# A change to a kernel

A Trainium2 kernel in raw Bass. Each change is traced through the code before it is run; then its result is given, and at the end why.

## The inputs

The reference program's inputs, by name, type and shape:

~~~text
x: float32 [16, 256, 320]
ctx_2048: float32 [16, 256, 512]
fside_S_0: float32 [256]
L0_xattn_Wq: float32 [320, 320]
L0_xattn_Wk: float32 [512, 320]
L0_xattn_Wv: float32 [512, 320]
L0_xattn_Wk_ip: float32 [512, 320]
L0_xattn_Wv_ip: float32 [512, 320]
L0_xattn_Wout: float32 [320, 320]
L0_xattn_bout: float32 [320]
L1_xattn_W_q: float32 [320, 320]
L1_xattn_W_k: float32 [512, 320]
L1_xattn_W_v: float32 [512, 320]
L1_xattn_W_k_ip: float32 [512, 320]
L1_xattn_W_v_ip: float32 [512, 320]
L1_xattn_W_out: float32 [320, 320]
L1_xattn_b_out: float32 [320]
~~~

## The kernel

This version passes the check below. Parts that the changes do not touch are left out, as marked.

~~~python
from contextlib import ExitStack
import concourse.bass as bass
from concourse import mybir
F32 = mybir.dt.float32
F32R = mybir.dt.float32r
BF16 = mybir.dt.bfloat16
ALU = mybir.AluOpType
ACT = mybir.ActivationFunctionType
AX = mybir.AxisListType
B, S, C, CD, H, D = 16, 256, 320, 512, 20, 16
T = 256
HG = 4
NGRP = H // HG
SLOT = 32
CK, CC = 112, (0, 112, 208)
TWICE = 3 * CK - C
MT = [(0, 112), (112, 112), (224, 96)]
OF_GROUP = ((0,), (0, 1), (1,), (1, 2), (2,))
KC = CD // 128
Q_PARTS = (0, 1, 0)
K_PARTS = (0, 0, 1)
KQ, KM = 65, 65
STACKS = 2 * len(Q_PARTS)
LEAD = 11
SCALE = float(D) ** -0.5
EPS = 1e-12
NP = 8
T0, T1 = -2 * H, B * H + 3 * H
def due(t, off):
    b, r = divmod(t - off, H)
    return b + 1 if r == 0 and 0 <= b + 1 < B else None
def due_group(t, off):
    g, r = divmod(t - off, HG)
    return g if r == 0 and 0 <= g < B * NGRP else None
class Ring:
    def __init__(self, banks):
        self.banks, self.freed, self.bank = banks, [], {}
    def take(self, key, freed):
        n = len(self.freed)
        self.freed.append(freed)
        self.bank[key] = self.banks[n % len(self.banks)]
        return self.bank[key], self.freed[n - len(self.banks)] if n >= len(self.banks) else None
def product(e, out, pairs):
    for n, (lhs, rhs) in enumerate(pairs):
        ins = e.matmul(out, lhs, rhs, start=(n == 0), stop=(n == len(pairs) - 1))
    return ins
def product3(e, out, lhs, rhs, cut_l, cut_r, chunks):
    return product(e, out, [(cut_l(lhs[i], c), cut_r(rhs[j], c)) for c in range(chunks) for i, j in ((0, 0), (1, 0), (0, 1))])
def semaphores(nc, ctx, tag, names):
    return {n: ctx.enter_context(nc.semaphore(tag + n)) for n in names.split()}
def whole(w_dr):
    return w_dr.rearrange("(k p) n -> p k n", p=128)
def stage(flat, n0, k):
    return flat[:, n0:n0 + k * C].rearrange("p (k n) -> p k n", n=C)
def layer0(nc, ctx, a, parts_h, x1, x1_t):
    NT, NI, NG, NV = 77, T - 77, 2, D + 1
    TRK = KM + 2 * NG
    AT = dict(q=(-9, -5, -1), k=(-8, -4, 0), spill=(-7, -3, 1), x_in=-22, xts=-14, c_in=-15, cts=-1, tl=2, norm=3, g0=3, tpt=4,
              sem=6, v=(10, 14, 18), xb_in=50, num=44, xb=54, hst=48, htl=49, om=(64, 67), y=(65, 68), yt=(70, 71), out=69, out_t=73)
    def sb(name, shape, dt=F32):
        return ctx.enter_context(nc.sbuf_tensor(name + "_0", shape, dt))
    def pair(name, shape):
        return sb(name + "H", shape, F32R), sb(name + "L", shape, F32R)
    def bank(name):
        return ctx.enter_context(nc.psum_tensor(name + "_0", [128, 512], F32))
    WQ, WO = pair("WQ", [128, 3, C]), pair("WO", [128, 3, C])
    WK, WKI = sb("WK", [128, KC, C]), sb("WKI", [128, KC, C])
    WV, WVI = pair("WV", [128, KC, C]), pair("WVI", [128, KC, C])
    BIAS, IDENT, MASK = sb("BIAS", [128, C]), sb("IDENT", [128, 128]), sb("MASK", [128, 2])
    XT, XTS = sb("XT", [128, 3, S]), pair("XTS", [128, 3, S])
    CT, CTS = sb("CT", [128, KC, T]), pair("CTS", [128, KC, T])
    QKF, PARTS = sb("QKF", [128, 3, 2 * S]), sb("PARTS", [128, 3, 2, 2 * S], F32R)
    QS, KS, SEL = sb("QS", [TRK, H, S], F32R), sb("KS", [TRK, H, T], F32R), sb("SEL", [2 * NG, T])
    MX, NH = sb("MX", [128, 2, 2, 8]), sb("NH", [8, 2, 2, S], F32R)
    P, TA, PVS = sb("P", [128, NP, 2 * S]), sb("TA", [128, 2, 2 * S]), sb("PVS", [128, 2 * S])
    ON = sb("ON", [128, 2, 2, 2, H * NV])
    HS, HT, Y, YT, XB = sb("HS", [128, 2, C]), pair("HT", [128, 3, S]), sb("Y", [128, 2, C]), sb("YT", [128, 3, S]), sb("XB", [128, 2, C])
    R1 = sb("R1", [128, 2, 2, H])
    VA, VB = sb("VA", [NT, 2, H, SLOT]), sb("VB", [128, 2, 2, H, SLOT])
    IPONE, G0 = sb("IPONE", [128, H]), sb("G0", [NT, T])
    TPM, TP, TPT = sb("TPM", [128, 4, 2]), sb("TP", [128, 2, NT]), sb("TPT", [NT, S])
    SN, ST, TMP = sb("SN", [128, 2, 2, NI]), sb("ST", [128, 2, 2 * S]), sb("TMP", [128, 2, 2, NI])
    NAT = [bank(f"NAT{k}") for k in range(2)]
    TR = [bank(f"TR{k}") for k in range(2)]
    PV = bank("PV")
# ... lines 86 to 93 left out
    FILLS = 6
# ... lines 95 to 230 left out
            b = due(t, AT["sem"])
# ... lines 232 to 355 left out
            b = due(t, AT["sem"])
# ... lines 357 to 384 left out
        e.tensor_tensor(WQ[1][0:CK, :, :], q_raw[0:CK, :, :], WQ[0][0:CK, :, :].bitcast(F32), ALU.subtract).then_inc(q["w_lo"], 1)
        e.wait_ge(q["w_hi"], 2)
        e.tensor_tensor(WV[1][:, :, :], v_raw, WV[0][:, :, :].bitcast(F32), ALU.subtract).then_inc(q["w_lo"], 1)
        e.wait_ge(q["w_hi"], 3)
        e.tensor_tensor(WVI[1][:, :, :], vi_raw, WVI[0][:, :, :].bitcast(F32), ALU.subtract).then_inc(q["w_lo"], 1)
        e.wait_ge(q["w_hi"], 4)
        e.tensor_tensor(WO[1][0:CK, :, :], o_raw[0:CK, :, :], WO[0][0:CK, :, :].bitcast(F32), ALU.subtract).then_inc(q["w_lo"], 1)
# ... lines 392 to 397 left out
        e.tensor_copy(VB[:, :, 0, :, D], IPONE[:, :].unsqueeze(1).broadcast_to([128, 2, H])).then_inc(q["fill"], 1)
# ... lines 399 to 429 left out
                e.scalar_tensor_tensor(NH[0:8, g % 2, 1, :], ring.bank["mxt", g][0:8, 0:S], -1.0, NH[0:8, g % 2, 0, :].bitcast(F32),
                                       ALU.mult, ALU.subtract).then_inc(q["nm"], 1)
# ... lines 432 to 459 left out
                    e.tensor_tensor(Y[:, i, :], ring.bank["om", b, i][:, 0:C], XB[:, i, :], ALU.add).then_inc(q["y"], 1)
# ... lines 461 to 521 left out
    def _(e):
        def load_x(b):
            for c, c0 in enumerate(CC):
                e.dma_start(XT[0:CK, c, :], a["x_t"][b, c0:c0 + CK, :]).then_inc(q["x_in"], 16)
        def load_ctx(b):
            e.dma_start(CT[:, :, :], a["ctx_t"][b].rearrange("(k q) t -> q k t", q=128)).then_inc(q["c_in"], 16)
        def spill(b, m):
            m0, mn = MT[m]
            e.wait_ge(q["qk_lo"], 3 * b + m + 1)
            for i in range(2):
                e.dma_start(parts_h[b % 2, i, :, m0:m0 + mn, :].rearrange("j r t -> r j t"),
                            PARTS[0:mn, m, :, i * S:(i + 1) * S].bitcast(F32)).then_inc(q[f"spilled{m}"], 16)
        def stack(b, hg):
            h0, h1 = HG * hg, HG * hg + HG
            for r in range(len(Q_PARTS)):
                for i, dst, parts, n in ((0, QS, Q_PARTS, S), (1, KS, K_PARTS, T)):
                    e.dma_start(dst[16 * r:16 * r + 16, h0:h1, 0:n].bitcast(F32),
                                parts_h[b % 2, i, parts[r], D * h0:D * h1, 0:n].rearrange("(h d) t -> d h t", d=D)).then_inc(q[f"stack{hg}"], 16)
# ... lines 540 to 560 left out
        for t in range(T0, T1):
            g = due_group(t, HG - LEAD + 1)
            if g is not None:
                b, hg = divmod(g, NGRP)
                e.wait_ge(q["nm"], g + 1)
                for part in range(2):
                    for grp in range(NG):
# ... lines 568 to 571 left out
            if g is not None:
# ... lines 573 to 575 left out
                if b:
                    e.wait_ge(q["tr"], HG * (g - NGRP) + HG)
                stack(b, hg)
            for m, off in enumerate(AT["spill"]):
# ... lines 580 to 593 left out
                e.dma_start(x1[b].rearrange("(a q) c -> q a c", q=128), Y[:, :, :]).then_inc(q["store"], 16)
            b = due(t, AT["out_t"])
            if b is not None:
                e.wait_ge(q["yts"], 2 * b + 2)
                for c, c0 in enumerate(CC):
                    e.dma_start(x1_t[b, c0 + TWICE * (c // 2):c0 + CK, :], YT[TWICE * (c // 2):CK, c, :]).then_inc(q["store_t"], 16)
            b = due(t, AT["x_in"])
            if b is not None and b > 1:
                e.wait_ge(q["xt_lo"], 3 * b)
                load_x(b)
            b = due(t, AT["c_in"])
            if b:
                e.wait_ge(q["ct_lo"], b)
                e.wait_ge(q["g0"], b)
                load_ctx(b)
        e.wait_ge(q["store"], 16 * B)
        e.wait_ge(q["store_t"], 48 * B)
        for hg in range(NGRP):
            e.wait_ge(q[f"stack{hg}"], 16 * STACKS * B)
def layer1(nc, ctx, a, parts_h, vall, x1, x1_t, out):
    NT, NI, NV = T - 4, 4, D + 6
    N2 = NT - 128
    TRK = KM + 2
    AT = dict(q=(-3, 1, 5), k=(-2, 2, 6), spill=(-1, 3, 7), x_in=-22, xts=-12, c_in=-18, cts=-6, gr=(4, 8), v=(10, 12), kbd=12, scm=14,
              vip_in=20, vip=26, cmb=46, root=(46, 47, 48, 49), sem=(50, 51, 52), fu=53, tx=(54, 55, 56), ptt=56, ipm=59, hst=62, om=(69, 73), out=75,
              xb_in=59, xb=63)
    ONCE = -12
    NS, NZ, NIP = 4, 5, B * NI
    def sb(name, shape, dt=F32):
        return ctx.enter_context(nc.sbuf_tensor(name + "_1", shape, dt))
    def pair(name, shape):
        return sb(name + "H", shape, F32R), sb(name + "L", shape, F32R)
    def bank(name):
        return ctx.enter_context(nc.psum_tensor(name + "_1", [128, 512], F32))
    WQ, WO = pair("WQ", [128, 3, C]), pair("WO", [128, 3, C])
    WK, WV = pair("WK", [128, KC, C]), pair("WV", [128, KC, C])
    BIAS, IDENT, MASK = sb("BIAS", [128, C]), sb("IDENT", [128, 128]), sb("MASK", [128, 2])
    XT, XTS = sb("XT", [128, 3, S]), pair("XTS", [128, 3, S])
    CT, CTS = sb("CT", [128, KC, T]), pair("CTS", [128, KC, T])
    QKF, PARTS = sb("QKF", [128, 3, 2 * S]), sb("PARTS", [128, 3, 2, 2 * S], F32R)
    QS, KS = sb("QS", [TRK, H, S], F32R), sb("KS", [TRK, H, T], F32R)
    MX, NH = sb("MX", [128, 2, 2, 8]), sb("NH", [4, 2, 2, S], F32R)
    P, PVS = sb("P", [128, NP, 2 * S]), sb("PVS", [128, S])
    PH, PM = sb("PH", [128, NS, 2 * S], F32R), sb("PM", [128, 2, 2 * S])
    ZP = sb("ZP", [128, NZ, 2 * S])
    GH, GL = sb("GH", [128, 2, 3, 128], F32R), sb("GL", [128, 2, 3, 128], F32R)
    E21, ONES, HALF = sb("E21", [128, SLOT]), sb("ONES", [128, 128]), sb("HALF", [128, NIP])
    ON = sb("ON", [128, 2, 2, H * NV])
    HS, HT, XB = sb("HS", [128, 2, C]), pair("HT", [128, 3, S]), sb("XB", [128, 2, C])
    RZ = sb("RZ", [128, 2, H])
    VB = sb("VB", [128, 2, 2, H, SLOT])
    KIP, RN = sb("KIP", [128, 3, NIP]), sb("RN", [128, 2, NIP])
    KMASK, KBD = sb("KMASK", [128, 8, 4]), sb("KBD", [128, 3, 8, 4])
    VMASK, VIP, SC = sb("VMASK", [80, C]), sb("VIP", [80, 2, C]), sb("SC", [128, 2, 2, 80])
    NRM, FU, FM, PT = sb("NRM", [128, 4, 2, H]), sb("FU", [128, 5, 2, 80]), sb("FM", [128, 4, 2, H]), sb("PT", [80, S])
    NAT = [bank(f"NAT{k}") for k in range(2)]
    TR = [bank(f"TR{k}") for k in range(2)]
    PV, GP = bank("PV"), bank("GP")
    ring = Ring([bank(f"MISC{k}") for k in range(2)])
    q = semaphores(nc, ctx, "s1_", "w_q w_k w_v w_rest w_sel sel x_in c_in xn_in spilled0 spilled1 spilled2 stack0 stack1 stack2 stack3 "
                   "stack4 mrow0 mrow1 store fill clear clear_q w_hi w_lo xt_hi xt_lo ct_hi ct_lo qk qk_f qk_hi qk_lo gr vc gh gl w_ip once once_s once_q rn "
                   "vall_out vip_in kbd scm sc vip vm v nat mx mxt nh nm tr exp ph pm gp zp pm_q pv pvs ont on cmb nrm fu fexp tx "
                   "ptt pt ipm hs hst ht_hi ht_lo om y xb")
    flat = P[:, :, :].rearrange("p r n -> p (r n)")
    q_raw, k_raw, v_raw = stage(flat, 0, 3), stage(flat, 3 * C, KC), stage(flat, (3 + KC) * C, KC)
    o_raw = stage(PM[:, :, :].rearrange("p r n -> p (r n)"), 0, 3)
    ki_raw = stage(ON[:, :, :, :].rearrange("p b a n -> p (b a n)"), 0, KC)
    vi_raw = stage(ZP[:, :, :].rearrange("p r n -> p (r n)"), 0, KC)
    once = XB[:, :, :].rearrange("p a n -> p (a n)")
    CIP, SQ = (once[:, n * KC * NIP:(n + 1) * KC * NIP].rearrange("p (k n) -> p k n", n=NIP) for n in range(2))
    VALL = HS[0:NIP, 0, :]
    rows = PV[0:4, S:2 * S]
    SEL = VIP[0:2, 0, 0:T]
    FILLS = 10
    block = ctx.enter_context(nc.Block())
    def heads_of(b):
        return ON[:, b % 2, :, :].rearrange("p a (h s) -> p a h s", s=NV)
    @block.tensor
    def _(e):
        for t in range(T0, T1):
            s = t + LEAD
            if 0 <= s < B * H:
                b, h = divmod(s, H)
                if s == 0:
                    e.wait_ge(q["w_rest"], 8 * 16)
                    e.wait_ge(q["sel"], 16)
                    e.wait_ge(q["fill"], FILLS)
                if h % HG == 0:
                    e.wait_ge(q[f"stack{h // HG}"], 16 * STACKS * (b + 1))
                if s >= 2:
                    e.wait_ge(q["mx"], s - 1)
                for i in range(2):
                    ins = e.matmul(NAT[s % 2][:, i * T:(i + 1) * T], QS[0:KQ, h, i * 128:(i + 1) * 128],
                                   KS[0:KQ, h, :], start=True, stop=True)
                ins.then_inc(q["nat"], 1)
            g = due_group(t, HG - LEAD + 1)
            if g is not None:
                if g:
                    e.wait_ge(q["nm"], g)
                if g >= 4:
                    e.wait_ge(q["pvs"], g - 3)
                e.wait_ge(q["mx"], HG * g + HG)
                for i in range(2):
                    ins = e.transpose(rows[:, i * 128:(i + 1) * 128], MX[:, g % 2, i, 0:4], IDENT[:, :])
                ins.then_inc(q["mxt"], 1)
            s = t
            if 0 <= s < B * H:
# ... lines 701 to 703 left out
                if s >= 2:
                    e.wait_ge(q["exp"], s - 1)
                for i in range(2):
                    ins = e.matmul(TR[s % 2][:, i * S:(i + 1) * S], KS[0:TRK, h, i * 128:(i + 1) * 128],
                                   QS[0:TRK, h, :], start=True, stop=True)
                ins.then_inc(q["tr"], 1)
            s = t - 2
            if 0 <= s < B * H:
                b, h = divmod(s, H)
                p, k = b % 2, s % NS
                if h == 0:
                    e.wait_ge(q["gl"], 3 * (b + 1))
                e.wait_ge(q["ph"], s + 1)
                if s:
                    e.wait_ge(q["zp"], s)
                p0, p1 = PH[:, k, 0:S], PH[0:N2, k, S:2 * S]
                product(e, GP[:, 0:S], [(GH[:, p, 0, :], p0), (GL[:, p, 0, :], p0)])
                product(e, GP[:, S:2 * S], [(GH[:, p, 1, :], p0), (GL[:, p, 1, :], p0), (GH[0:N2, p, 2, :], p1),
                                            (GL[0:N2, p, 2, :], p1)]).then_inc(q["gp"], 1)
            g = due_group(t, HG + 2)
            if g is not None:
                b, hg = divmod(g, NGRP)
                heads = [(j, HG * hg + j, (HG * g + j) % NP) for j in range(HG)]
                if hg == 0:
                    e.wait_ge(q["v"], 2 * (b + 1))
                    e.wait_ge(q["vc"], 2 * (b + 1))
                e.wait_ge(q["exp"], HG * g + HG)
                if g:
                    e.wait_ge(q["pvs"], g)
                e.wait_ge(q["nm"], min(g + 4, B * NGRP))
                e.wait_ge(q["zp"], HG * g + HG)
                for i in range(2):
                    for j, h, r in heads:
                        e.matmul(PV[SLOT * j:SLOT * (j + 1), 0:S], VB[:, b % 2, i, h, :], P[:, r, i * S:(i + 1) * S],
                                 start=i == 0, stop=False)
                for i in range(2):
                    for j, h, r in heads:
                        ins = e.matmul(PV[SLOT * j:SLOT * (j + 1), 0:S], E21[:, :], ZP[:, (HG * g + j) % NZ, i * S:(i + 1) * S],
                                       start=False, stop=i == 1)
                ins.then_inc(q["pv"], 1)
            for m, off in enumerate(AT["k"]):
                b = due(t, off)
# ... lines 746 to 797 left out
            for m, off in enumerate(AT["q"]):
                b = due(t, off)
                if b is not None:
# ... lines 801 to 804 left out
                    if m == 0:
                        if b == 0:
                            e.wait_ge(q["w_lo"], 1)
                        e.wait_ge(q["xt_lo"], 3 * (b + 1))
                    product3(e, k[0:mn, 0:S], WQ, XTS, lambda w, c: w[0:CK, c, m0:m0 + mn], lambda x, c: x[0:CK, c, :], 3)
# ... lines 810 to 819 left out
            for n, off in enumerate(AT["v"]):
                b = due(t, off)
                if b is not None:
# ... lines 823 to 825 left out
                    if b == 0 and n == 0:
                        e.wait_ge(q["w_lo"], 3)
                    product3(e, k[0:w_n, 0:C], CTS, WV, lambda x, c: x[:, c, t0:t0 + w_n], lambda y, c: y[:, c, :], KC).then_inc(q["vm"], 1)
            b = due(t, AT["scm"])
            if b is not None:
                k, free = ring.take(("scm", b), (q["sc"], b + 1))
                e.wait_ge(*free)
                e.wait_ge(q["kbd"], 2 * (b + 1))
                e.wait_ge(q["qk_f"], 3 * (b + 1))
                for i in range(2):
                    for m, (_, mn) in enumerate(MT):
                        w = mn // 4
                        ins = e.matmul(k[:, i * 80 + m * 28:i * 80 + m * 28 + w], QKF[0:mn, m, i * 128:(i + 1) * 128],
                                       KBD[0:mn, m, 0:w // 4, :], start=True, stop=True)
                ins.then_inc(q["scm"], 1)
            if t == ONCE:
                k, free = ring.take("kip", (q["once_s"], 2))
# ... lines 843 to 852 left out
                e.wait_ge(q["once_q"], 1)
                e.wait_ge(q["fill"], FILLS)
                product(e, k[:, 0:NIP], [(ONES[:, :], SQ[:, c, :]) for c in range(KC)]).then_inc(q["once"], 1)
    @block.scalar
    def _(e):
# ... lines 858 to 863 left out
        e.wait_ge(q["w_k"], 16)
        e.copy(WK[0][:, :, :], k_raw).then_inc(q["w_hi"], 1)
        e.wait_ge(q["w_v"], 16)
        e.copy(WV[0][:, :, :], v_raw).then_inc(q["w_hi"], 1)
        e.wait_ge(q["w_rest"], 8 * 16)
        e.copy(WO[0][0:CK, :, :], o_raw[0:CK, :, :]).then_inc(q["w_hi"], 1)
        for t in range(T0, T1):
            g = due_group(t, HG - LEAD + 1)
            if g is not None:
                if g >= 2:
                    e.wait_ge(q[f"mrow{g % 2}"], 32 * (g // 2))
                e.wait_ge(q["mxt"], g + 1)
                e.mul(NH[0:4, g % 2, 0, :], rows, -1.0).then_inc(q["nh"], 1)
            s = t
            if 0 <= s < B * H:
                if s >= NP and s % HG == 0:
                    e.wait_ge(q["pv"], (s - NP) // HG + 1)
                if s == 0:
                    e.wait_ge(q["w_lo"], 4)
                e.wait_ge(q["tr"], s + 1)
                e.activation(P[:, s % NP, :], TR[s % 2][:, :], ACT.Exp, scale=SCALE).then_inc(q["exp"], 1)
                if s >= NS:
                    e.wait_ge(q["gp"], s - NS + 1)
                e.wait_ge(q["exp"], s + 1)
                e.mul(PH[:, s % NS, :], P[:, s % NP, :], 0.5).then_inc(q["ph"], 1)
            g = due_group(t, HG + 2)
            if g is not None:
                if g:
                    e.wait_ge(q["ont"], g)
                e.wait_ge(q["pv"], g + 1)
                e.copy(PVS[:, :], PV[:, 0:S]).then_inc(q["pvs"], 1)
            for m, off in enumerate(AT["k"]):
                b = due(t, off)
                if b is not None:
                    mn, k = MT[m][1], ring.bank["qk", b, m]
                    if b and m == 0:
                        e.wait_ge(q["qk_lo"], 3 * b)
                        e.wait_ge(q["scm"], b)
                    if b:
                        e.wait_ge(q[f"spilled{m}"], 32 * b)
                    e.wait_ge(q["qk"], 3 * b + m + 1)
                    e.copy(QKF[0:mn, m, 0:S + NT], k[0:mn, 0:S + NT]).then_inc(q["qk_f"], 1)
                    e.copy(PARTS[0:mn, m, 0, 0:S + NT], k[0:mn, 0:S + NT]).then_inc(q["qk_hi"], 1)
            g = due_group(t, HG + 5)
            if g is not None:
                b, hg = divmod(g, NGRP)
                if b >= 2 and hg == 0:
                    e.wait_ge(q["hs"], 2 * (b - 1))
                e.wait_ge(q["ont"], g + 1)
                e.copy(ON[:, b % 2, :, :].rearrange("p a (h s) -> p a h s", s=NV)[:, :, HG * hg:HG * hg + HG, :],
                       ring.bank["on", g][:, 0:256].rearrange("p (v h s) -> p v h s", v=2, s=SLOT)[:, :, :, 0:NV]).then_inc(q["on"], 1)
            b = due(t, AT["fu"])
            if b is not None:
                if b:
                    e.wait_ge(q["fu"], 10 * b)
                e.wait_ge(q["fu"], 10 * b + 5)
                e.activation(FU[:, 4, :, :], FU[:, 3, :, :], ACT.Exp).then_inc(q["fexp"], 1)
            b = due(t, AT["ptt"])
            if b is not None:
                if b:
                    e.wait_ge(q["ipm"], 2 * b)
                e.wait_ge(q["ptt"], b + 1)
                e.copy(PT[:, :], ring.bank["ptt", b][0:80, 0:S]).then_inc(q["pt"], 1)
            b = due(t, AT["hst"])
            if b is not None:
                if b:
                    e.wait_ge(q["om"], 2 * b)
                for i in range(2):
                    e.wait_ge(q["hst"], 2 * b + i + 1)
                    e.copy(HT[0][0:CK, :, i * 128:(i + 1) * 128],
                           ring.bank["hst", b, i][0:CK, 0:384].rearrange("p (c q) -> p c q", c=3)).then_inc(q["ht_hi"], 1)
            for c in range(3):
                b = due(t, AT["xts"] + c)
# ... lines 937 to 941 left out
            for n, off in enumerate(AT["gr"]):
                b = due(t, off)
                if b is not None:
                    k, p = ring.bank["gr", b, n], b % 2
                    w_n, c0 = ((128, NT), (N2, N2))[n]
                    if n == 0:
                        if b == 0:
                            e.wait_ge(q["fill"], FILLS)
                        if b >= 2:
                            e.wait_ge(q["pv"], NGRP * (b - 1))
                            e.wait_ge(q["gp"], H * (b - 1))
                    e.wait_ge(q["gr"], 2 * b + n + 1)
                    e.copy(VB[0:w_n, p, n, :, D + 1:D + 5], k[0:w_n, c0:c0 + 4].unsqueeze(1).broadcast_to([w_n, H, 4])).then_inc(q["vc"], 1)
                    if n == 0:
                        e.copy(GH[:, p, 0, :], k[:, 0:128]).then_inc(q["gh"], 1)
                        e.mul(GH[:, p, 1, 0:N2], k[:, 128:NT], 2.0).then_inc(q["gh"], 1)
                    else:
                        e.copy(GH[0:N2, p, 2, 0:N2], k[0:N2, 0:N2]).then_inc(q["gh"], 1)
            for n, off in enumerate(AT["v"]):
                b = due(t, off)
                if b is not None:
                    w_n = (128, N2)[n]
                    e.wait_ge(q["vm"], 2 * b + n + 1)
                    e.copy(VB[0:w_n, b % 2, n, :, 0:D], ring.bank["v", b, n][0:w_n, 0:C].rearrange("p (h d) -> p h d", d=D)).then_inc(q["v"], 1)
            b = due(t, AT["cts"])
            if b is not None:
                if b:
                    e.wait_ge(q["vm"], 2 * b)
                e.wait_ge(q["c_in"], 16 * (b + 1))
                e.copy(CTS[0][:, :, :], CT[:, :, :]).then_inc(q["ct_hi"], 1)
# ... lines 972 to 977 left out
                e.copy(VALL, ring.bank["vall"][0:NIP, 0:C]).then_inc(q["once_s"], 1)
    @block.vector
    def _(e):
        e.memset(KS[0:32, :, NT:T].bitcast(F32), 0.0).then_inc(q["clear"], 1)
        e.memset(KS[32:64, :, :].bitcast(F32), 0.0).then_inc(q["clear"], 1)
        e.memset(KS[64:65, :, :].bitcast(F32), 0.0).then_inc(q["clear"], 1)
        e.memset(q_raw[0:TWICE, 2, :], 0.0).then_inc(q["clear"], 1)
        e.memset(o_raw[0:TWICE, 2, :], 0.0).then_inc(q["clear"], 1)
        e.wait_ge(q["w_hi"], 1)
        e.tensor_tensor(WQ[1][0:CK, :, :], q_raw[0:CK, :, :], WQ[0][0:CK, :, :].bitcast(F32), ALU.subtract).then_inc(q["w_lo"], 1)
        e.wait_ge(q["w_hi"], 2)
        e.tensor_tensor(WK[1][:, :, :], k_raw, WK[0][:, :, :].bitcast(F32), ALU.subtract).then_inc(q["w_lo"], 1)
        e.wait_ge(q["w_hi"], 3)
        e.tensor_tensor(WV[1][:, :, :], v_raw, WV[0][:, :, :].bitcast(F32), ALU.subtract).then_inc(q["w_lo"], 1)
        e.wait_ge(q["w_hi"], 4)
        e.tensor_tensor(WO[1][0:CK, :, :], o_raw[0:CK, :, :], WO[0][0:CK, :, :].bitcast(F32), ALU.subtract).then_inc(q["w_lo"], 1)
        e.memset(VB[:, :, :, :, :], 0.0).then_inc(q["fill"], 1)
        e.memset(GH[:, :, :, :].bitcast(F32), 0.0).then_inc(q["fill"], 1)
        e.memset(GL[:, :, :, :].bitcast(F32), 0.0).then_inc(q["fill"], 1)
        e.memset(E21[:, :], 0.0).then_inc(q["fill"], 1)
        e.memset(ONES[:, :], 1.0).then_inc(q["fill"], 1)
        e.memset(HALF[:, :], 0.5).then_inc(q["fill"], 1)
        e.memset(KBD[:, :, :, :], 0.0).then_inc(q["fill"], 1)
        e.wait_ge(q["fill"], 7)
        e.memset(E21[:, 21:22], 4.0).then_inc(q["fill"], 1)
        e.memset(VB[:, :, 0, :, D:D + 1], 1.0).then_inc(q["fill"], 1)
        e.memset(VB[0:N2, :, 1, :, D:D + 1], 1.0).then_inc(q["fill"], 1)
        for t in range(T0, T1):
            s = t + LEAD
            if 0 <= s < B * H:
                b, h = divmod(s, H)
                g, j, k = s // HG, h % HG, s % 2
                if j == 0 and g >= 2:
                    e.wait_ge(q["mxt"], g - 1)
                e.wait_ge(q["nat"], s + 1)
                e.tensor_reduce(MX[:, g % 2, :, j], NAT[k][:, :].rearrange("p (a t) -> p a t", a=2)[:, :, 0:NT], AX.X,
                                ALU.max).then_inc(q["mx"], 1)
            s = t - 2
            if 0 <= s < B * H:
                if s >= NZ:
                    e.wait_ge(q["pv"], (s - NZ) // HG + 1)
                e.wait_ge(q["pm"], s + 1)
                e.wait_ge(q["pm_q"], s + 1)
                e.wait_ge(q["gp"], s + 1)
                if s == 0:
                    e.wait_ge(q["once"], 2)
                e.tensor_tensor(ZP[:, s % NZ, :], GP[:, :], PM[:, s % 2, :], ALU.mult).then_inc(q["zp"], 1)
            s = t - 1
            if 0 <= s < B * H:
                if s >= 2:
                    e.wait_ge(q["zp"], s - 1)
                e.wait_ge(q["ph"], s + 1)
                e.tensor_tensor(PM[:, s % 2, 0:S], P[:, s % NP, 0:S], PH[:, s % NS, 0:S].bitcast(F32), ALU.subtract).then_inc(q["pm"], 1)
            g = due_group(t, HG - LEAD + 1)
            if g is not None:
                e.wait_ge(q["nh"], g + 1)
                e.scalar_tensor_tensor(NH[0:4, g % 2, 1, :], rows, -1.0, NH[0:4, g % 2, 0, :].bitcast(F32), ALU.mult, ALU.subtract).then_inc(q["nm"], 1)
            b = due(t, AT["cmb"])
            if b is not None:
                if b:
                    e.wait_ge(q["tx"], b)
                    e.wait_ge(q["nrm"], 4 * b)
                e.wait_ge(q["on"], NGRP * (b + 1))
                e.reciprocal(RZ[:, :, :], heads_of(b)[:, :, :, D]).then_inc(q["cmb"], 1)
                e.tensor_scalar(NRM[:, 0, :, :], heads_of(b)[:, :, :, D + 5], 0.0, None, ALU.max).then_inc(q["cmb"], 1)
            F = [FU[:, k, :, :].rearrange("p a (h n) -> p a h n", n=4) for k in range(5)]
            b = due(t, AT["sem"][0])
            if b is not None:
                e.wait_ge(q["nrm"], 4 * b + 4)
                e.wait_ge(q["cmb"], 6 * b + 2)
                e.tensor_tensor(NRM[:, 2, :, :], NRM[:, 1, :, :], RZ[:, :, :], ALU.mult).then_inc(q["cmb"], 1)
                e.wait_ge(q["cmb"], 6 * b + 3)
                e.tensor_scalar(NRM[:, 2, :, :], NRM[:, 2, :, :], EPS, None, ALU.max).then_inc(q["cmb"], 1)
                e.wait_ge(q["cmb"], 6 * b + 4)
                e.reciprocal(NRM[:, 3, :, :], NRM[:, 2, :, :]).then_inc(q["cmb"], 1)
                e.wait_ge(q["cmb"], 6 * b + 5)
                e.scalar_tensor_tensor(NRM[:, 3, :, :], NRM[:, 3, :, :], 0.5, RZ[:, :, :], ALU.mult, ALU.mult).then_inc(q["cmb"], 1)
            b = due(t, AT["sem"][1])
            if b is not None:
                e.wait_ge(q["cmb"], 6 * b + 6)
                e.tensor_tensor(F[0], heads_of(b)[:, :, :, D + 1:D + 5], NRM[:, 3, :, :].unsqueeze(3).broadcast_to([128, 2, H, 4]),
                                ALU.mult).then_inc(q["fu"], 1)
                if b == 0:
                    e.wait_ge(q["rn"], 3)
                if b:
                    e.wait_ge(q["ptt"], b)
                e.wait_ge(q["fu"], 10 * b + 1)
                e.tensor_tensor(FU[:, 1, :, :].rearrange("p a (h n) -> p (a h) n", n=4), FU[:, 0, :, :].rearrange("p a (h n) -> p (a h) n", n=4),
                                RN[:, 1, NI * b:NI * b + NI].unsqueeze(1).broadcast_to([128, 2 * H, 4]), ALU.mult).then_inc(q["fu"], 1)
            b = due(t, AT["sem"][2])
            if b is not None:
                e.wait_ge(q["sc"], b + 1)
                e.wait_ge(q["fu"], 10 * b + 2)
                e.tensor_tensor(FU[:, 2, :, :], FU[:, 1, :, :], SC[:, b % 2, :, :], ALU.add).then_inc(q["fu"], 1)
                e.wait_ge(q["fu"], 10 * b + 3)
                e.tensor_reduce(FM[:, 0, :, :], F[2], AX.X, ALU.max).then_inc(q["fu"], 1)
                if b:
                    e.wait_ge(q["fexp"], b)
                e.wait_ge(q["fu"], 10 * b + 4)
                e.tensor_tensor(F[3], F[2], FM[:, 0, :, :].unsqueeze(3).broadcast_to([128, 2, H, 4]), ALU.subtract).then_inc(q["fu"], 1)
            b = due(t, AT["tx"][0])
            if b is not None:
                e.wait_ge(q["fexp"], b + 1)
                e.tensor_reduce(FM[:, 1, :, :], F[4], AX.X, ALU.add).then_inc(q["fu"], 1)
                e.wait_ge(q["fu"], 10 * b + 6)
                e.reciprocal(FM[:, 2, :, :], FM[:, 1, :, :]).then_inc(q["fu"], 1)
                e.wait_ge(q["fu"], 10 * b + 7)
                for i in range(2):
                    e.tensor_scalar(FM[:, 3, i, :], FM[:, 2, i, :], MASK[:, i:i + 1], None, ALU.mult).then_inc(q["fu"], 1)
            b = due(t, AT["tx"][1])
            if b is not None:
                e.wait_ge(q["fu"], 10 * b + 9)
                e.tensor_tensor(F[1], F[4], FM[:, 3, :, :].unsqueeze(3).broadcast_to([128, 2, H, 4]), ALU.mult).then_inc(q["fu"], 1)
            b = due(t, AT["tx"][2])
            if b is not None:
                if b:
                    e.wait_ge(q["hst"], 2 * b)
                e.tensor_tensor(HS[:, :, :].rearrange("p a (h d) -> p a h d", d=D), heads_of(b)[:, :, :, 0:D],
                                RZ[:, :, :].unsqueeze(3).broadcast_to([128, 2, H, D]), ALU.mult).then_inc(q["tx"], 1)
            b = due(t, AT["ipm"])
            if b is not None:
                e.wait_ge(q["tx"], b + 1)
                for i in range(2):
                    e.wait_ge(q["ipm"], 2 * b + i + 1)
                    e.tensor_tensor(HS[:, i, :], HS[:, i, :], ring.bank["ipm", b, i][:, 0:C], ALU.add).then_inc(q["hs"], 1)
            b = due(t, AT["hst"])
            if b is not None:
                if b:
                    e.wait_ge(q["om"], 2 * b)
                for i in range(2):
                    e.wait_ge(q["ht_hi"], 2 * b + i + 1)
                    e.tensor_tensor(HT[1][0:CK, :, i * 128:(i + 1) * 128],
                                    ring.bank["hst", b, i][0:CK, 0:384].rearrange("p (c q) -> p c q", c=3),
                                    HT[0][0:CK, :, i * 128:(i + 1) * 128].bitcast(F32), ALU.subtract).then_inc(q["ht_lo"], 1)
            for i, off in enumerate(AT["om"]):
                b = due(t, off)
                if b is not None:
                    if i == 0:
                        e.wait_ge(q["xb"], b + 1)
                    e.wait_ge(q["om"], 2 * b + i + 1)
                    e.tensor_tensor(XB[:, i, :], ring.bank["om", b, i][:, 0:C], XB[:, i, :], ALU.add).then_inc(q["y"], 1)
            for n, off in enumerate(AT["gr"]):
                b = due(t, off)
                if b is not None:
                    k, p = ring.bank["gr", b, n], b % 2
                    if n == 0 and b >= 2:
                        e.wait_ge(q["gp"], H * (b - 1))
                    e.wait_ge(q["gh"], 3 * b + (2, 3)[n])
                    if n == 0:
                        e.tensor_tensor(GL[:, p, 0, :], k[:, 0:128], GH[:, p, 0, :].bitcast(F32), ALU.subtract).then_inc(q["gl"], 1)
                        e.scalar_tensor_tensor(GL[:, p, 1, 0:N2], k[:, 128:NT], 2.0, GH[:, p, 1, 0:N2].bitcast(F32), ALU.mult,
                                               ALU.subtract).then_inc(q["gl"], 1)
                    else:
                        e.tensor_tensor(GL[0:N2, p, 2, 0:N2], k[0:N2, 0:N2], GH[0:N2, p, 2, 0:N2].bitcast(F32), ALU.subtract).then_inc(q["gl"], 1)
            b = due(t, AT["kbd"])
            if b is not None:
                if b == 0:
                    e.wait_ge(q["once_s"], 2)
                if b:
                    e.wait_ge(q["scm"], b)
                own = KIP[:, :, NI * b:NI * b + NI]
                e.tensor_tensor(KBD[0:112, 0:2, :, :], KMASK[0:112, :, :].unsqueeze(1).broadcast_to([112, 2, 8, 4]),
                                own[0:112, 0:2, :].unsqueeze(2).broadcast_to([112, 2, 8, 4]), ALU.mult).then_inc(q["kbd"], 1)
                e.tensor_tensor(KBD[0:96, 2, :, :], KMASK[0:96, :, :], own[0:96, 2, :].unsqueeze(1).broadcast_to([96, 8, 4]),
                                ALU.mult).then_inc(q["kbd"], 1)
            b = due(t, AT["scm"])
            if b is not None:
                e.wait_ge(q["scm"], b + 1)
                e.tensor_scalar(SC[:, b % 2, :, :], ring.bank["scm", b][:, 0:160].rearrange("p (a n) -> p a n", a=2), SCALE, None,
                                ALU.mult).then_inc(q["sc"], 1)
            if t == ONCE:
                e.wait_ge(q["once"], 3)
                e.tensor_copy(RN[:, 0, :], ring.bank["rnm"][:, 0:NIP]).then_inc(q["rn"], 1)
            if t == ONCE + 1:
                e.wait_ge(q["once_q"], 2)
                e.tensor_scalar(RN[:, 0, :], RN[:, 1, :], EPS, None, ALU.max).then_inc(q["rn"], 1)
                e.wait_ge(q["rn"], 2)
                e.reciprocal(RN[:, 1, :], RN[:, 0, :]).then_inc(q["rn"], 1)
    @block.gpsimd
    def _(e):
        e.memset(QS[32:64, :, :].bitcast(F32), 0.0).then_inc(q["clear_q"], 1)
        e.memset(QS[64:65, :, :].bitcast(F32), 0.0).then_inc(q["clear_q"], 1)
        e.wait_ge(q["clear_q"], 2)
        for c in range(3):
            e.wait_ge(q["xt_hi"], c + 1)
            e.tensor_tensor(XTS[1][0:CK, c, :], XT[0:CK, c, :], XTS[0][0:CK, c, :].bitcast(F32), ALU.subtract).then_inc(q["xt_lo"], 1)
        for t in range(T0, T1):
            s = t - 1
            if 0 <= s < B * H:
                if s == 0:
                    e.wait_ge(q["w_lo"], 4)
                if s >= 2:
                    e.wait_ge(q["zp"], s - 1)
                e.wait_ge(q["ph"], s + 1)
                e.tensor_tensor(PM[:, s % 2, S:2 * S], P[:, s % NP, S:2 * S], PH[:, s % NS, S:2 * S].bitcast(F32), ALU.subtract).then_inc(q["pm_q"], 1)
            for m, off in enumerate(AT["k"]):
                b = due(t, off)
                if b is not None:
                    mn = MT[m][1]
                    e.wait_ge(q["qk_hi"], 3 * b + m + 1)
                    e.tensor_tensor(PARTS[0:mn, m, 1, 0:S + NT], QKF[0:mn, m, 0:S + NT], PARTS[0:mn, m, 0, 0:S + NT].bitcast(F32), ALU.subtract).then_inc(q["qk_lo"], 1)
            b = due(t, AT["xb"])
            if b is not None:
                e.wait_ge(q["xn_in"], 16 * (b + 1))
                e.tensor_tensor(XB[:, :, :], XB[:, :, :], BIAS[:, :].unsqueeze(1).broadcast_to([128, 2, C]), ALU.add).then_inc(q["xb"], 1)
            for n, off in enumerate(AT["root"]):
                b = due(t, off)
                if b is not None:
                    i, h0 = n // 2, n % 2 * (H // 2)
                    if n == 0:
                        if b == 0:
                            e.wait_ge(q["fill"], FILLS)
                        else:
                            e.wait_ge(q["cmb"], 6 * b)
                        e.wait_ge(q["cmb"], 6 * b + 2)
                    e.tensor_tensor(NRM[:, 1, i, h0:h0 + H // 2], NRM[:, 0, i, h0:h0 + H // 2], HALF[:, 0:H // 2], ALU.pow).then_inc(q["nrm"], 1)
            for c in range(3):
                b = due(t, AT["xts"] + c)
                if b:
                    if c == 0:
                        e.wait_ge(q["qk"], 3 * b)
                    e.wait_ge(q["xt_hi"], 3 * b + c + 1)
                    e.tensor_tensor(XTS[1][0:CK, c, :], XT[0:CK, c, :], XTS[0][0:CK, c, :].bitcast(F32), ALU.subtract).then_inc(q["xt_lo"], 1)
            b = due(t, AT["cts"])
            if b is not None:
                if b:
                    e.wait_ge(q["vm"], 2 * b)
                e.wait_ge(q["ct_hi"], b + 1)
                e.tensor_tensor(CTS[1][:, :, :], CT[:, :, :], CTS[0][:, :, :].bitcast(F32), ALU.subtract).then_inc(q["ct_lo"], 1)
            b = due(t, AT["vip"])
            if b is not None:
                e.wait_ge(q["vip_in"], 16 * (b + 1))
                e.tensor_tensor(VIP[:, b % 2, :], VIP[:, b % 2, :], VMASK[:, :], ALU.mult).then_inc(q["vip"], 1)
            if t == ONCE - 1:
                e.wait_ge(q["w_ip"], 48)
                e.tensor_tensor(SQ, CIP, CIP, ALU.mult).then_inc(q["once_q"], 1)
            if t == ONCE:
                e.wait_ge(q["fill"], FILLS)
                e.wait_ge(q["rn"], 1)
                e.tensor_tensor(RN[:, 1, :], RN[:, 0, :], HALF[:, :], ALU.pow).then_inc(q["once_q"], 1)
    @block.sync
    def _(e):
        def load_x(b):
            for c, c0 in enumerate(CC):
                e.dma_start(XT[0:CK, c, :], x1_t[b, c0:c0 + CK, :]).then_inc(q["x_in"], 16)
        def load_ctx(b):
            e.dma_start(CT[:, :, :], a["ctx_t"][b].rearrange("(k q) t -> q k t", q=128)).then_inc(q["c_in"], 16)
        def spill(b, m):
            m0, mn = MT[m]
            e.wait_ge(q["qk_lo"], 3 * b + m + 1)
            for i, n in enumerate((S, NT)):
                e.dma_start(parts_h[b % 2, i, :, m0:m0 + mn, 0:n].rearrange("j r t -> r j t"),
                            PARTS[0:mn, m, :, i * S:i * S + n].bitcast(F32)).then_inc(q[f"spilled{m}"], 16)
        def stack(b, hg):
            h0, h1 = HG * hg, HG * hg + HG
            for r in range(len(Q_PARTS)):
                for i, dst, parts, n in ((0, QS, Q_PARTS, S), (1, KS, K_PARTS, NT)):
                    e.dma_start(dst[16 * r:16 * r + 16, h0:h1, 0:n].bitcast(F32),
                                parts_h[b % 2, i, parts[r], D * h0:D * h1, 0:n].rearrange("(h d) t -> d h t", d=D)).then_inc(q[f"stack{hg}"], 16)
# ... lines 1237 to 1259 left out
        for t in range(T0, T1):
            g = due_group(t, HG - LEAD + 1)
            if g is not None:
                b, hg = divmod(g, NGRP)
                e.wait_ge(q["nm"], g + 1)
                for part in range(2):
                    e.dma_start(QS[KM + part:KM + part + 1, HG * hg:HG * hg + HG, :].bitcast(F32),
                                NH[0:HG, g % 2, part, :].bitcast(F32)).then_inc(q[f"mrow{g % 2}"], 16)
            g = due_group(t, -4 * HG)
            if g is not None:
                b, hg = divmod(g, NGRP)
                for m in OF_GROUP[hg]:
                    e.wait_ge(q[f"spilled{m}"], 32 * (b + 1))
                if b:
                    e.wait_ge(q["tr"], HG * (g - NGRP) + HG)
                stack(b, hg)
            for m, off in enumerate(AT["spill"]):
                b = due(t, off)
                if b is not None:
                    if b >= 2:
                        for hg in (g for g in range(NGRP) if m in OF_GROUP[g]):
                            e.wait_ge(q[f"stack{hg}"], 16 * STACKS * (b - 1))
                    spill(b, m)
            if t == ONCE:
                e.wait_ge(q["once_s"], 3)
                e.dma_start(vall, VALL).then_inc(q["vall_out"], 16)
            b = due(t, AT["vip_in"])
            if b is not None:
                if b == 0:
                    e.wait_ge(q["vall_out"], 16)
                    e.wait_ge(q["sel"], 16)
                if b >= 2:
                    e.wait_ge(q["ipm"], 2 * (b - 1))
                e.dma_start(VIP[:, b % 2, :], vall[NI * b:NI * b + NI, :].unsqueeze(0).broadcast_to([H, NI, C])).then_inc(q["vip_in"], 16)
            b = due(t, AT["xb_in"])
            if b is not None:
                if b:
                    e.wait_ge(q["store"], 16 * b)
                else:
                    e.wait_ge(q["once"], 3)
                e.dma_start(XB[:, :, :], x1[b].rearrange("(a q) c -> q a c", q=128)).then_inc(q["xn_in"], 16)
            b = due(t, AT["out"])
            if b is not None:
                e.wait_ge(q["y"], 2 * b + 2)
                e.dma_start(out[b].rearrange("(a q) c -> q a c", q=128), XB[:, :, :]).then_inc(q["store"], 16)
            b = due(t, AT["x_in"])
            if b is not None and b > 1:
                e.wait_ge(q["xt_lo"], 3 * b)
                load_x(b)
            b = due(t, AT["c_in"])
            if b:
                e.wait_ge(q["ct_lo"], b)
                load_ctx(b)
        e.wait_ge(q["store"], 16 * B)
        for hg in range(NGRP):
            e.wait_ge(q[f"stack{hg}"], 16 * STACKS * B)
def build(nc, a, out):
    x1 = nc.dram_tensor("x1", (B, S, C), F32, kind="Internal").ap()
    x1_t = nc.dram_tensor("x1_t", (B, C, S), F32, kind="Internal").ap()
    parts = nc.dram_tensor("qk_parts", (2, 2, 2, C, S), F32, kind="Internal").ap()
    vall = nc.dram_tensor("v_ip", (B * 4, C), F32, kind="Internal").ap()
    with ExitStack() as ctx:
        layer0(nc, ctx, a, parts, x1, x1_t)
    with ExitStack() as ctx:
        layer1(nc, ctx, a, parts, vall, x1, x1_t, out)
def kernel(**inputs):
# ... lines 1326 to 1349 left out
    for name, v in arr.items():
        arrays[f"in_{name}"] = v
        args[name] = nc.dram_tensor(f"in_{name}", v.shape, mybir.dt.from_np(v.dtype), kind="ExternalInput").ap()
    out = nc.dram_tensor("out_0", (B, S, C), F32, kind="ExternalOutput").ap()
# ... lines 1354 to 1357 left out
~~~

## The check

Each version is built for the chip and then run in the instruction-level simulator with its race detector on. The run must end, and the outputs must be finite and agree with the reference within bounds. A version can fail by a data race, a semaphore race, a deadlock, NaN or inf, wrong values, a read of memory that it has not written, or a refusal by the build. The simulator fills memory that was never written with NaN and refuses most reads of bytes that still belong to an earlier tile. The race detector takes semaphore waits and drains, with what follows from them, as order. Queue order serves between TensorE's matmuls and transposes, except in the row-tile case below; on another engine it does not order a compute instruction's write after an earlier compute instruction's read, whatever the distance. It also counts as data races, when nothing orders them, two engines on one PSUM bank and 32-partition quadrant, reads included; two matmuls from different row tiles of one tiling mode into one bank and quadrant; and two Pool instructions in which different Q7 cores both read or both write the same 16 partitions, the cores being counted from each operand's start partition. A wait on an engine's compute instruction covers its earlier compute instructions. Most reads of SBUF or PSUM bytes last written under another tensor's name are refused, padding included.

## Change 1, to the kernel above

~~~diff
--- before.py
+++ after.py
@@ -615,7 +615,7 @@
     N2 = NT - 128
     TRK = KM + 2
     AT = dict(q=(-3, 1, 5), k=(-2, 2, 6), spill=(-1, 3, 7), x_in=-22, xts=-12, c_in=-18, cts=-6, gr=(4, 8), v=(10, 12), kbd=12, scm=14,
-              vip_in=20, vip=26, cmb=46, root=(46, 47, 48, 49), sem=(50, 51, 52), fu=53, tx=(54, 55, 56), ptt=56, ipm=59, hst=62, om=(69, 73), out=75,
+              vip_in=20, vip=32, cmb=46, root=(46, 47, 48, 49), sem=(52, 53, 54), fu=55, tx=(56, 57, 58), ptt=59, ipm=61, hst=64, om=(69, 73), out=75,
               xb_in=59, xb=63)
     ONCE = -12
     NS, NZ, NIP = 4, 5, B * NI
@@ -652,7 +652,7 @@
     ring = Ring([bank(f"MISC{k}") for k in range(2)])
     q = semaphores(nc, ctx, "s1_", "w_q w_k w_v w_rest w_sel sel x_in c_in xn_in spilled0 spilled1 spilled2 stack0 stack1 stack2 stack3 "
                    "stack4 mrow0 mrow1 store fill clear clear_q w_hi w_lo xt_hi xt_lo ct_hi ct_lo qk qk_f qk_hi qk_lo gr vc gh gl w_ip once once_s once_q rn "
-                   "vall_out vip_in kbd scm sc vip vm v nat mx mxt nh nm tr exp ph pm gp zp pm_q pv pvs ont on cmb nrm fu fexp tx "
+                   "vall_out vip_in kbd scm sc vip vm v nat mx mxt nh nm tr exp ph pm gp zp pv pvs ont on cmb nrm fu fexp tx "
                    "ptt pt ipm hs hst ht_hi ht_lo om y xb")
     flat = P[:, :, :].rearrange("p r n -> p (r n)")
     q_raw, k_raw, v_raw = stage(flat, 0, 3), stage(flat, 3 * C, KC), stage(flat, (3 + KC) * C, KC)
@@ -885,7 +885,7 @@
                 if s >= NS:
                     e.wait_ge(q["gp"], s - NS + 1)
                 e.wait_ge(q["exp"], s + 1)
-                e.mul(PH[:, s % NS, :], P[:, s % NP, :], 0.5).then_inc(q["ph"], 1)
+                e.copy(PH[:, s % NS, :], P[:, s % NP, :]).then_inc(q["ph"], 1)
             g = due_group(t, HG + 2)
             if g is not None:
                 if g:
@@ -999,7 +999,7 @@
         e.memset(HALF[:, :], 0.5).then_inc(q["fill"], 1)
         e.memset(KBD[:, :, :, :], 0.0).then_inc(q["fill"], 1)
         e.wait_ge(q["fill"], 7)
-        e.memset(E21[:, 21:22], 4.0).then_inc(q["fill"], 1)
+        e.memset(E21[:, 21:22], 1.0).then_inc(q["fill"], 1)
         e.memset(VB[:, :, 0, :, D:D + 1], 1.0).then_inc(q["fill"], 1)
         e.memset(VB[0:N2, :, 1, :, D:D + 1], 1.0).then_inc(q["fill"], 1)
         for t in range(T0, T1):
@@ -1017,7 +1017,6 @@
                 if s >= NZ:
                     e.wait_ge(q["pv"], (s - NZ) // HG + 1)
                 e.wait_ge(q["pm"], s + 1)
-                e.wait_ge(q["pm_q"], s + 1)
                 e.wait_ge(q["gp"], s + 1)
                 if s == 0:
                     e.wait_ge(q["once"], 2)
@@ -1027,7 +1026,8 @@
                 if s >= 2:
                     e.wait_ge(q["zp"], s - 1)
                 e.wait_ge(q["ph"], s + 1)
-                e.tensor_tensor(PM[:, s % 2, 0:S], P[:, s % NP, 0:S], PH[:, s % NS, 0:S].bitcast(F32), ALU.subtract).then_inc(q["pm"], 1)
+                e.scalar_tensor_tensor(PM[:, s % 2, :], P[:, s % NP, :], 2.0, PH[:, s % NS, :].bitcast(F32), ALU.mult,
+                                       ALU.subtract).then_inc(q["pm"], 1)
             g = due_group(t, HG - LEAD + 1)
             if g is not None:
                 e.wait_ge(q["nh"], g + 1)
@@ -1162,14 +1162,6 @@
             e.wait_ge(q["xt_hi"], c + 1)
             e.tensor_tensor(XTS[1][0:CK, c, :], XT[0:CK, c, :], XTS[0][0:CK, c, :].bitcast(F32), ALU.subtract).then_inc(q["xt_lo"], 1)
         for t in range(T0, T1):
-            s = t - 1
-            if 0 <= s < B * H:
-                if s == 0:
-                    e.wait_ge(q["w_lo"], 4)
-                if s >= 2:
-                    e.wait_ge(q["zp"], s - 1)
-                e.wait_ge(q["ph"], s + 1)
-                e.tensor_tensor(PM[:, s % 2, S:2 * S], P[:, s % NP, S:2 * S], PH[:, s % NS, S:2 * S].bitcast(F32), ALU.subtract).then_inc(q["pm_q"], 1)
             for m, off in enumerate(AT["k"]):
                 b = due(t, off)
                 if b is not None:
~~~

### Trace

**Step 1. Hunks in order.**
- `AT` of layer 1: `vip` 26→32, `sem` +2, `fu` 55, `tx` 56–58, `ptt` 59, `ipm` 61, `hst` 64. It touches FU, NRM, HS, PT, VIP and the MISC ring.
- Semaphore list: `pm_q` goes.
- Scalar: PH becomes a copy of P instead of half of it.
- Vector setup: E21 column 21 becomes 1.0 instead of 4.0.
- Vector zp: the wait on `pm_q` goes.
- Vector pm: one instruction writes all 512 columns of PM as 2P − PH.
- Pool: the per-head subtract goes, with its waits on `w_lo` 4, `zp` s−1 and `ph` s+1.

**Step 2. Are the values still right?** Before, h = P/2 rounded, PM = P − h, and the product was weighted by 4. Now h' = P rounded = 2h, and PM = 2P − h' = 2(P − h). So GP doubles and PM doubles, and ZP is four times as large with weight 1.0. Scaling by powers of two leaves the rounding alone. Same result. Column 21 is D+5, which `NRM[:, 0]` reads. No fault.

**Step 3. Operands of the new instruction.** P, PH and PM are SBUF tensors over 128 partitions, 512 columns each, both tensor inputs starting in quadrant 0. P is written whole from TR. Legal, and every byte has been written.

**Step 4. Slot reuse.** PM slot s%2: s=2 waits `zp` ≥ 1, so zp(0) has read it. P slot: exp(8) waits `pv` ≥ 1, and pv(0) waited `zp` ≥ 4, which follows pm(0..3). PH slot: the write for s=4 waits `gp` ≥ 1, which says nothing about pm(0). It also waits `tr` ≥ 5; tr(4) stands on the PE queue behind gp(1), which waited `zp` ≥ 1, and zp(0) waited `pm` ≥ 1. Ordered.

**Step 5. First write of PM over `o_raw`.** o_raw covers 960 of PM's 1024 columns. pm(0) waits `ph` ≥ 1; exp(0) on Scalar waits `w_lo` ≥ 4, which follows the last subtract that reads o_raw. The line `if s == 0: e.wait_ge(q["w_lo"], 4)` on Scalar closes it for s=1 too.

**Step 6. Setup data that Pool reads without its `w_lo` wait.** BIAS (t=63) and VMASK (t=32) come with the weight loads. Pool waits `ct_hi` ≥ 1 at t=−6, and Scalar made that copy inside its loop, behind its own `w_rest` 128 wait. HALF is covered by `fill`. Ordered.

**Step 7. Retimed chain.** sem at 52–54, exp of FU at 55, tx at 56–58, ptt at 59, ipm at 61, hst at 64, om at 69. Root n=3 is at 49, before sem at 52. tx[2] at 58 waits `hst` 2b, produced at 44+20b. The counts 10b and 6b are unchanged. The order of production is kept.

**Step 8. Can the ring deadlock?** ipm now falls on t≡1 mod 20, together with q of m=1, whose bank is held until k at t≡2. If ipm came after q in the body, its second take would meet that held bank. The printed k loop starts at line 744 and the q loop at 798; the ipm code is in the left-out part, not before `AT["k"]`. If it is in 746–797 it precedes q and both takes can drain. The deciding lines are left out; no printed line shows a cycle.

**Step 9. Sync against ipm.** `vip_in` for b at t=20+20b waits `ipm` 2(b−1), from PE at t=21+20b. Does PE need Sync past 20+20b by then? The stack for PE's s=t+11 was issued five ticks ahead, and mrow six ticks ahead. No cycle.

**Step 10. What did Pool's per-head work order besides PM?** Before, each zp waited `pm_q`, so PE, Vector and Sync could not run far beyond Pool. Double-buffered work on one semaphore needs examining: `vip_in`. Pool waits `e.wait_ge(q["vip_in"], 16 * (b + 1))`, and the DMA for b+1 increments the same semaphore. Is DMA b+1 issued only after Pool's wait for b has passed?

First trip: DMA 1 at Sync t=40. Sync at t=39 runs spill(2,0), waiting `qk_lo` ≥ 7, which Pool gives at t=38, behind vip(0) at t=32. Ordered.
Middle, b=7: DMA 8 at t=180; spill(9,0) at 179 needs Pool's t=178, behind vip(7) at 172. Ordered.
Last, b=14: DMA 15 at t=320; spill(16,0) does not exist, since `due` stops at B.

**Step 11. The last trip in full.** vip(14) is at Pool t=312, waiting for `vip_in` 240. Sync's waits before t=320:
- spill(15,2) at 307: `qk_lo` 48, Pool t=306, before 312.
- mrow g=79 at 310: `nm`, from Vector.
- out(12) at 315: `y` 26, behind xb(12), Pool t=303.
- xb_in(13) at 319: `store` 208.
- DMA 15 itself: `ipm` ≥ 28, PE's ipm(13) at t=321.

What can PE at t=321 have inherited from Pool? ipm(13) follows the root results, `nrm` 56, Pool t=309. It naturally needs `vip` 14, Pool t=292. Its gp and zp waits lead to Vector's pm, which now waits only for Scalar. Pool's next consumed results after t=312 are xb(13) at 323 and root(14) at 326; Vector needs these at 329 and 332. cts(15) was at 294, xts(15) at 288–290. So nothing printed puts Pool's wait at 312 before DMA 15.

Before the change, vip(14) was at t=306 and pm_q for s=306 came from Pool t=307; zp(306) waited for it, and PE at 319 followed. The removed wait was the link.

**Step 12. Consequence.** To the detector, DMA 15's increment on `vip_in` is ordered neither after Pool's wait for 240 nor after DMA 14's increment. To it, the wait for 240 can then be met in part by DMA 15's increments. The Trainium skill's DMA page says a DMA's +1s come from up to 16 engines that finish independently, and warns that two DMAs in flight on one semaphore let a wait pass before the earlier one has landed. Issue on one Sync queue does not by itself order the two DMAs' increments. VIP slots differ (0 and 1), and slot 1's reuse is covered by `ipm` 28, so DMA 15 races no data of its own. The counter is where the race lies.

**Step 13. Other Pool consumers.** `xn_in`: DMA b+1 waits `store`, behind y, behind `xb` b+1; ordered. `x_in` and `c_in` wait for `xt_lo` and `ct_lo`. NRM slot 1 is held by `cmb` 6b, QKF by `qk_lo` 3b. These hold.

**Step 14. Weighing.** Arithmetic, slots, first reads and operands hold. The ring order rests partly on left-out lines. The finding is the unordered `vip_in` increment for batch 15 against Pool's wait for batch 14, left open once `pm_q` is gone and vip moves to 32. The forecast is a semaphore race.

Verdict before the run: it fails with a semaphore race (chance of passing: 17 in 100).

### Result

The version failed with a semaphore race.

~~~text
SemaphoreRace: SP (I-32895) increments semaphore 214:s1_vip_in from 240 to 256 and is not ordered after Pool (I-31530)'s wait for it >= 240, which can be met by SP (I-32821) (incremented it to 240) and also by this update: on hardware the wait may pass after either.
~~~

## Trying a fix

Step 12 found this fault: Pool's wait for 240 is that of `vip(14)`; Sync's DMA 14 raises `vip_in` to 240 and DMA 15 to 256. By `due` they fall at ticks 292, 280 and 300, not the trace's later ones. DMA b must await `vip` b.

~~~diff
--- before.py
+++ after.py
@@ -1283,4 +1283,6 @@
                 if b >= 2:
                     e.wait_ge(q["ipm"], 2 * (b - 1))
+                if b:
+                    e.wait_ge(q["vip"], b)
                 e.dma_start(VIP[:, b % 2, :], vall[NI * b:NI * b + NI, :].unsqueeze(0).broadcast_to([H, NI, C])).then_inc(q["vip_in"], 16)
             b = due(t, AT["xb_in"])
~~~

`vip` reaches b only when Pool has finished batch b−1, behind its wait for 16b on `vip_in`, so every later increment is ordered after that wait. Sync waits at tick 20b for Pool at tick 20b−8; Pool needs no DMA issued from tick 20b on to get there, so no cycle shows. The main risk is a second race, hidden by this one, among the retimed steps or the left-out lines. Chance of passing: 88 in 100.

The patched version passed the check.

The run confirms that this wait removes the reported race and shows no deadlock or hidden race; the patched version was not run on a chip. It cures the fault, giving up the chance to issue DMA b before Pool finishes batch b−1. "DMA b must await `vip` b" is too strong: Sync's own wait for 16b on `vip_in` before DMA b would order the increment after those that Pool's wait counted. One `vip_in` semaphore per VIP slot, with Pool's wait changed to match, would likely do too, resting on left-out PE waits.

## Why change 1 failed

An increment that a wait did not count, but by which it can also be met, must be ordered after that wait or after the increments it counted; the message shows neither order. Before the change, two links protected these lines: the `pm_q` wait, and root work behind `vip` on Pool, which likely feeds `ipm` through left-out PE lines. Removing the one and moving `vip` past the other opened it.

The trace in hindsight. Steps 10 to 12 decided it, and the cause is the real one. Absolute batch times in several steps are 20 too late. Step 10: "DMA 1 at Sync t=40" is 20. Step 6: "BIAS (t=63) and VMASK (t=32)" are 43 and 12, and the `ct_hi` ≥ 1 wait "at t=−6" is at −26. Step 7: `hst` 2b is produced at 24+20b, not "44+20b". Step 9: "t=20+20b" and "t=21+20b" are 20b and 1+20b. Step 11: "spill(15,2) at 307" is 287. Head and group times do not shift, so "mrow g=79 at 310" is not before the DMA at 300; the last one before it is g=76 at 298. The list of Sync's waits also leaves out the stack of g=79 at 300, whose `tr` wait for 300 leads to PE at 299. Also "vip(14) was at t=306 and pm_q for s=306" should be 286 and s=286, and "PE at 319" should be 299.

"The removed wait was the link" is incomplete: the root at 287 to 289 also followed vip(14) at 286. Step 8 rested on left-out lines; the patched version, which passed, shows no ring deadlock.

To carry over. When a change removes per-iteration work from an engine or delays a consumer there, recheck each semaphore reused across batches for what orders the next increment after the consumer's wait or after the increments that the wait counts, especially in the last batches, where prefetch work that gave the order has ended.
